# A change to a kernel

A Trainium2 kernel in raw Bass for eight cores. Each change is traced through the code before it is run; then its result is given, and at the end why.

## The inputs

From the reference program:

~~~python
kernel_name = 'mk_sandwich_d1_jaxref_1024_bdba94'
def setup_inputs(seed: int = 0):
    np.random.seed(seed)
    _w = jnp.asarray
    def _L0_attn_setup():
        import jax, jax.numpy as jnp
        import numpy as np
        B, S, H = (8, 2048, 1024)
        key = jax.random.key(seed)
        k1, k2, k3 = jax.random.split(key, 3)
        x = jax.random.normal(k1, (B, S, H), dtype=jnp.float32)
        W_qkv = jax.random.normal(k2, (3 * H, H), dtype=jnp.float32) / np.sqrt(H)
        W_out = jax.random.normal(k3, (H, H), dtype=jnp.float32) / np.sqrt(H)
        return {'x': x, 'W_qkv': W_qkv, 'W_out': W_out}
    _L0_attn_in = _L0_attn_setup()
    def _L0_ffn_setup():
        import jax, jax.numpy as jnp
        import numpy as np
        NUM_EXPERTS = 8
        TOP_K = 2
        key = jax.random.key(seed)
        ks = jax.random.split(key, 4)
        B, S, H, F = (4, 4096, 1024, 4096)
        x = jax.random.normal(ks[0], (B, S, H), dtype=jnp.float32)
        router_w = jax.random.normal(ks[1], (H, NUM_EXPERTS), dtype=jnp.float32) * 0.02
        w1 = jax.random.normal(ks[2], (H, F), dtype=jnp.float32) * 0.02
        b1 = jnp.zeros((F,), dtype=jnp.float32)
        w2 = jax.random.normal(ks[3], (F, H), dtype=jnp.float32) * 0.02
        b2 = jnp.zeros((H,), dtype=jnp.float32)
        return {'x': x, 'router_w': router_w, 'w1': w1, 'b1': b1, 'w2': w2, 'b2': b2}
    _L0_ffn_in = _L0_ffn_setup()
    _d = {
        "L0_attn_x": _L0_attn_in["x"],
        "L0_attn_W_qkv": _L0_attn_in["W_qkv"],
        "L0_attn_W_out": _L0_attn_in["W_out"],
        "L0_ffn_router_w": _L0_ffn_in["router_w"],
        "L0_ffn_w1": _L0_ffn_in["w1"],
        "L0_ffn_b1": _L0_ffn_in["b1"],
        "L0_ffn_w2": _L0_ffn_in["w2"],
        "L0_ffn_b2": _L0_ffn_in["b2"],
    }
    _x0 = _d["L0_attn_x"]
    _d["L0_attn_x"] = jax.random.normal(jax.random.fold_in(jax.random.key(seed), 1), (4, 4096, 1024), dtype=_x0.dtype)
    del _x0
    return _d
~~~

## The kernel

This version passes the check below.

~~~python
import numpy as np
import ml_dtypes
import concourse.bass as bass
import concourse.mybir as mybir
from concourse.bass_utils import run_bass_kernel_spmd
F32 = mybir.dt.float32
BF16 = mybir.dt.bfloat16
AF = mybir.ActivationFunctionType
ALU = mybir.AluOpType
AX = mybir.AxisListType.X
H = 1024
HC = 8
TQ = 2048
NQT = 16
NQG = 4
TKV = 4096
NKT = 32
FF = 4096
NFC = 32
ENGINES = ("sync", "gpsimd", "vector", "scalar", "tensor")
SEM_OF = {"vector": "vS", "scalar": "sS", "tensor": "tS", "gpsimd": "gS"}
RING = {"sync": ("ySy", 16), "gpsimd": ("yGp", 24)}
SEM_NAMES = (["vS", "sS", "tS", "gS"]
             + [f"ySy{i}" for i in range(16)]
             + [f"yGp{i}" for i in range(24)])
class Queues:
    def __init__(self):
        self.items = {e: [] for e in ENGINES}
        self.count = {n: 0 for n in SEM_NAMES}
        self.issued = {"sync": 0, "gpsimd": 0}
    def put(self, eng, fn, after=(), sig=True):
        name = SEM_OF[eng] if sig else None
        if sig:
            self.count[name] += 1
        self.items[eng].append((tuple(t for t in after if t), fn, name, 1))
        return (name, self.count[name]) if sig else None
    def dma(self, eng, fn, after=()):
        base, size = RING[eng]
        k = self.issued[eng]
        self.issued[eng] += 1
        name = f"{base}{k % size}"
        turn = [(name, self.count[name])] if self.count[name] else []
        self.count[name] += 16
        self.items[eng].append((tuple(t for t in after if t) + tuple(turn),
                                fn, name, 16))
        return (name, self.count[name])
    def now(self, eng):
        n = SEM_OF[eng]
        return (n, self.count[n]) if self.count[n] else None
    def emit(self, block, sems):
        for eng in ENGINES:
            def body(e, items=self.items[eng]):
                seen = {}
                for after, fn, name, inc in items:
                    for s, v in after:
                        if v > seen.get(s, 0):
                            e.wait_ge(sems[s], v)
                            seen[s] = v
                    ins = fn(e)
                    if name is not None:
                        ins.then_inc(sems[name], inc)
            getattr(block, eng)(body)
def build_program():
    nc = bass.Bass("TRN2", target_bir_lowering=False)
    def dram(name, shape, dt, kind="ExternalInput"):
        return nc.dram_tensor(name, shape, dt, kind=kind).ap()
    xo = dram("xo", [TQ, H], F32)
    xr = dram("xr", [TQ, H], F32)
    wq = dram("wq", [H, H], F32)
    wk = dram("wk", [H, H], F32)
    wv = dram("wv", [H, H], F32)
    wo = dram("wo", [H, H], F32)
    w1 = dram("w1", [H, FF], F32)
    w2 = dram("w2", [FF, H], F32)
    b1r = dram("b1r", [128, 32], F32)
    b2t = dram("b2t", [128, H], F32)
    rwr = dram("rwr", [128, 64], F32)
    idb = dram("idb", [128, 128], BF16)
    y = dram("y", [TQ, H], F32, "ExternalOutput")
    qs = dram("qs", [NQT, 128, H], BF16, "Internal")
    x2s = dram("x2s", [NQT, 128, H], F32, "Internal")
    xns = dram("xns", [TQ, H], BF16, "Internal")
    Q = Queues()
    V = lambda fn, after=(), sig=True: Q.put("vector", fn, after, sig)
    A = lambda fn, after=(), sig=True: Q.put("scalar", fn, after, sig)
    G = lambda fn, after=(), sig=True: Q.put("gpsimd", fn, after, sig)
    DS = lambda o, i, after=(): Q.dma(
        "sync", lambda e, o=o, i=i: e.dma_start(o, i), after)
    DG = lambda o, i, after=(): Q.dma(
        "gpsimd", lambda e, o=o, i=i: e.dma_start(o, i), after)
    DT = lambda o, i, after=(): Q.dma(
        "sync", lambda e, o=o, i=i: e.dma_start_transpose(o, i), after)
    def MM(o, l, m, first, last, after=(), sig=False):
        return Q.put("tensor", lambda e, o=o, l=l, m=m, f=first, s=last:
                     e.matmul(o, l, m, start=f, stop=s), after, sig)
    def TP(o, i, after=(), sig=False):
        return Q.put("tensor", lambda e, o=o, i=i:
                     e.transpose(o, i, ident[:, :]), after, sig)
    KB = 1024
    arena = nc.alloc_sbuf_tensor("arena", [128, 212800], mybir.dt.uint8)
    base = nc.sbuf_base - 212800
    def at(name, cols, dt, off):
        return nc.alloc_sbuf_tensor_at(name, [128, cols], dt,
                                       offset=base + off)
    R1, R2 = 0, 64 * KB
    T1, T2, AM, BM = 128 * KB, 144 * KB, 160 * KB, 176 * KB
    ST, QT, SM = 192 * KB, 200 * KB, 204 * KB
    xnT = at("xnT", HC * TKV, BF16, R1)
    stage = [at(f"stage{c}", H + 512, F32, R1 + (48 + 6 * c) * KB)
             for c in range(2)]
    w1b = at("w1b", HC * FF, BF16, R1)
    xn = at("xn", NKT * H, BF16, R2)
    w2b = at("w2b", NFC * H, BF16, R2)
    wqb = at("wqb", HC * H, BF16, T1)
    wkb = at("wkb", HC * H, BF16, T2)
    wvb = at("wvb", HC * H, BF16, T1)
    wob = at("wob", HC * H, BF16, T2)
    am = at("am", HC * H, BF16, AM)
    bm = at("bm", HC * H, BF16, BM)
    qst = [at(f"qst{n}", 4 * H, BF16, o)
           for n, o in enumerate((ST, BM, BM + 8 * KB))]
    pb = [at(f"pb{p}", TKV, BF16, T1 + p * 8 * KB) for p in range(2)]
    pT = [at(f"pT{p}", NKT * 128, BF16, T2 + p * 8 * KB) for p in range(2)]
    xf = [at(f"xf{p}", H, F32, AM + p * 4 * KB) for p in range(3)]
    xnb = [at(f"xnb{p}", H, BF16, AM + 12 * KB + p * 2 * KB) for p in range(2)]
    ub = [at(f"ub{p}", H, BF16, ST + p * 2 * KB) for p in range(2)]
    uT = [at(f"uT{p}", H, BF16, ST + 4 * KB + p * 2 * KB) for p in range(2)]
    qt = [at(f"qt{p}", H, BF16, QT + p * 2 * KB) for p in range(2)]
    x2T = [at(f"x2T{p}", HC * 512, BF16, T1 + p * 8 * KB) for p in range(2)]
    h1 = [at("h1a", 16 * 512, BF16, T2), at("h1b", 16 * 512, BF16, BM)]
    x2r = [at(f"x2r{p}", H, F32, AM + p * 4 * KB) for p in range(2)]
    yt = [at(f"yt{p}", H, F32, AM + 8 * KB + p * 4 * KB) for p in range(2)]
    b2b = at("b2b", H, F32, ST)
    small = [SM]
    def sm(name, cols, dt=F32):
        t = at(name, cols, dt, small[0])
        small[0] += (cols * (4 if dt is F32 else 2) + 31) // 32 * 32
        assert small[0] <= 212800
        return t
    ident = sm("ident", 128, BF16)
    eps = sm("eps", 1)
    mhalf = sm("mhalf", 1)
    b1f = sm("b1f", 32)
    rwb = sm("rwb", 64, BF16)
    st = sm("st", 4 * 12)
    mva = sm("mva", 2 * NKT)
    rsa = sm("rsa", NKT)
    nma = sm("nma", NKT)
    nmx = sm("nmx", 8)
    lsm = sm("lsm", 8)
    esm = sm("esm", 8)
    cfs = sm("cfs", 8)
    lws = sm("lws", 8)
    nmi = sm("nmi", 2)
    lsu = sm("lsu", 2)
    lin = sm("lin", 2)
    st1 = sm("st1", 2 * 12)
    st2 = sm("st2", 2 * 12)
    mv1 = sm("mv1", 2 * 2)
    mv2 = sm("mv2", 2 * 2)
    rs1 = sm("rs1", 2)
    rs2 = sm("rs2", 2)
    nm1 = sm("nm1", 2)
    nm2 = sm("nm2", 2)
    rl = sm("rl", 32)
    rmx = sm("rmx", 4)
    rex = sm("rex", 32)
    rsu = sm("rsu", 4)
    rt8 = sm("rt8", 32)
    rw4 = sm("rw4", 8)
    sc = sm("sc", 2 * 4)
    s2 = sm("s2", 2 * 4)
    ve = sm("ve", 2)
    sr = sm("sr", 2)
    pAll = nc.alloc_psum_tensor("pAll", [128, 4096], F32)
    bank = [pAll[:, b * 512:(b + 1) * 512] for b in range(8)]
    pair = [pAll[:, b * 1024:(b + 1) * 1024] for b in range(4)]
    tbank = [pAll[:, b * 512:(b + 1) * 512].bitcast(BF16) for b in range(8)]
    t_eps = V(lambda e: e.memset(eps[:, :], 1e-5))
    t_mh = V(lambda e: e.memset(mhalf[:, :], -0.5))
    t_q, t_k, t_x = [], [[], []], []
    def fetch_x(t):
        src = xo if t < NQT else xr
        row = (t % NQT) * 128
        t_x.append(DG(xn[:, t * H:(t + 1) * H], src[row:row + 128, :]))
    for c in range(2):
        row = slice(c * 128, (c + 1) * 128)
        f, b = stage[c], c * H
        k = DS(f[:, H:H + 512], wk[row, 0:512])
        q = DS(f[:, 0:H], wq[row, :])
        t_k[0].append(V(lambda e, f=f, b=b: e.tensor_copy(
            wkb[:, b:b + 512], f[:, H:H + 512]), [k]))
        t_q.append([V(lambda e, f=f, b=b, h=h: e.tensor_copy(
            wqb[:, b + h:b + h + 512], f[:, h:h + 512]), [q])
            for h in (0, 512)])
    t_id = DS(ident[:, :], idb[:, :])
    t_b1 = DS(b1f[:, :], b1r[:, :])
    for c in range(2, HC):
        row = slice(c * 128, (c + 1) * 128)
        q = DG(wqb[:, c * H:(c + 1) * H], wq[row, :])
        t_q.append([q, q])
        t_k[0].append(DG(wkb[:, c * H:c * H + 512], wk[row, 0:512]))
    for c in range(HC):
        row = slice(c * 128, (c + 1) * 128)
        t_k[1].append(DG(wkb[:, c * H + 512:(c + 1) * H], wk[row, 512:H]))
    for t in range(NQT):
        fetch_x(t)
    t_xT = [None] * NKT
    def keys(t):
        return xnT[:, t * H:(t + 1) * H].rearrange("p (c k) -> p c k", c=HC)
    def keys4(t, c):
        return xnT[:, t * H:(t + 4) * H].rearrange(
            "p (t c k) -> p c t k", t=4, c=HC)[:, c]
    t_ln = [None] * NKT
    t_rs = {}
    units = [[t] for t in range(8)] + [[t, t + 1] for t in range(8, NKT, 2)]
    def columns(u, buf):
        t = units[u]
        return buf[:, t[0]:t[-1] + 1]
    def moments(u):
        t = units[u]
        return mva[:, 2 * t[0]:2 * t[-1] + 2].rearrange("p (t k) -> p t k",
                                                        k=2)
    def stats_x(u):
        agg = []
        for t in units[u]:
            s = (t % 4) * 12
            xt = xn[:, t * H:(t + 1) * H]
            a = V(lambda e, s=s, xt=xt: e.bn_stats(st[:, s:s + 6],
                                                   xt[:, 0:512]), [t_x[t]])
            b = V(lambda e, s=s, xt=xt: e.bn_stats(st[:, s + 6:s + 12],
                                                   xt[:, 512:1024]))
            agg.append(V(lambda e, s=s, t=t: e.bn_aggr(
                mva[:, 2 * t:2 * t + 2], st[:, s:s + 12]), [a, b]))
        mv, r = moments(u), columns(u, rsa)
        a = A(lambda e: e.activation(r, mv[:, :, 1], AF.Ln, bias=eps[:, 0:1]),
              agg + [t_eps])
        t_rs[u] = A(lambda e: e.activation(r, r, AF.Exp, scale=-0.5), [a])
    def apply_x(u):
        mv, r, m = moments(u), columns(u, rsa), columns(u, nma)
        a = V(lambda e: e.scalar_tensor_tensor(m, mv[:, :, 0], -1.0, r,
                                               ALU.mult, ALU.mult), [t_rs[u]])
        for t in units[u]:
            xt = xn[:, t * H:(t + 1) * H]
            t_ln[t] = V(lambda e, xt=xt, t=t: e.tensor_scalar(
                xt, xt, rsa[:, t:t + 1], nma[:, t:t + 1], ALU.mult, ALU.add),
                [a])
            if t >= NQT:
                t_xT[t] = DT(keys(t), xt, [t_ln[t]])
    units_done = [0]
    applied = [0]
    def norm_apply():
        if applied[0] < units_done[0]:
            apply_x(applied[0])
            applied[0] += 1
    def norm_next():
        u = units_done[0]
        stats_x(u)
        if applied[0] < u:
            norm_apply()
        units_done[0] += 1
    free = {}
    def transpose_x(t):
        b = 6 + t % 2
        for j in range(HC):
            tok = TP(tbank[b][:, j * 128:(j + 1) * 128],
                     xn[:, t * H + j * 128:t * H + (j + 1) * 128],
                     [t_ln[t], t_id, free[b]] if j == 0 else (), j == HC - 1)
        dst = keys(t)
        src = tbank[b].rearrange("p (c t) -> p c t", c=HC)
        t_xT[t] = free[b] = A(lambda e: e.copy(dst, src), [tok])
    t_am = [[None] * HC, [None] * HC]
    def am_part(i, half, c, b, aft):
        return MM(bank[b], wqb[:, c * H + i * 128:c * H + (i + 1) * 128],
                  wkb[:, c * H + half * 512:c * H + (half + 1) * 512],
                  c == 0, c == HC - 1, aft, c == HC - 1)
    def am_out(i, half, b, done):
        o = am[:, i * H + half * 512:i * H + (half + 1) * 512]
        if half == 1 or i % 2 == 0:
            t = A(lambda e: e.mul(o, bank[b], 0.03125), [done])
        else:
            t = V(lambda e: e.tensor_scalar(o, bank[b], 0.03125, None,
                                            ALU.mult), [done])
        t_am[half][i] = free[b] = t
    for c in range(HC):
        for i in range(HC):
            tok = am_part(i, 0, c, i, [t_q[c][i // 4], t_k[0][c]])
            if c == HC - 1:
                am_out(i, 0, i, tok)
    norm_next()
    norm_next()
    for c in range(HC):
        for i in range(4):
            aft = [t_k[1][c]] if i == 0 else []
            if c == 0:
                aft.append(free[i])
            tok = am_part(i, 1, c, i, aft)
            if c == HC - 1:
                am_out(i, 1, i, tok)
    for i in range(4, HC):
        b = i if i < 6 else i - 6
        for c in range(HC):
            tok = am_part(i, 1, c, b, [free[b]] if c == 0 else ())
        if i == 4:
            norm_next()
            transpose_x(0)
            am_out(i, 1, b, tok)
        elif i == 5:
            norm_next()
            norm_apply()
            am_out(i, 1, b, tok)
            transpose_x(1)
        elif i == 6:
            am_out(i, 1, b, tok)
            transpose_x(2)
            transpose_x(3)
            norm_next()
        else:
            am_out(i, 1, b, tok)
    t_amm = tok
    t_v, t_o = [], []
    for c in range(0, HC, 2):
        t_v.append(DG(
            wvb[:, c * H:(c + 2) * H].rearrange("p (c o) -> p c o", c=2),
            wv[c * 128:(c + 2) * 128, :].rearrange("(c p) o -> p c o", p=128),
            [t_amm]))
        t_o.append(DG(
            wob[:, c * H:(c + 2) * H].rearrange("p (c o) -> p c o", c=2),
            wo[c * 128:(c + 2) * 128, :].rearrange("(c p) o -> p c o", p=128),
            [t_amm]))
    for t in range(NQT, NKT):
        fetch_x(t)
    t_rw = DG(rwb[:, :], rwr[:, :])
    t_qt, t_s = {}, {}
    def load_q(i):
        t_qt[i] = DS(qt[i % 2][:, :], qs[i],
                     [t_qs[i], t_s.get((i - 2, 3))])
    t_qs = [None] * NQT
    rot = [2]
    def next_free():
        b = rot[0] % 6
        rot[0] += 1
        return b
    def project_q(g, j, toks):
        b = next_free()
        for i in range(HC):
            aft = []
            if i == 0:
                aft = [free[b]] + t_xT[4 * g:4 * g + 4]
            if g == 0 and j % 4 == 0:
                aft.append(t_am[j // 4][i])
            tok = MM(bank[b], am[:, i * H + j * 128:i * H + (j + 1) * 128],
                     keys4(4 * g, i),
                     i == 0, i == HC - 1, aft, i == HC - 1)
        o = qst[g % 3][:, :].rearrange("p (k j t) -> p k j t", k=4,
                                       j=HC)[:, :, j]
        s = bank[b].rearrange("p (k t) -> p k t", k=4)
        war = t_qs[4 * (g - 3)] if g >= 3 else None
        free[b] = A(lambda e: e.copy(o, s), [tok, war])
        toks.append(free[b])
    t_bm = []
    def form_b(n):
        hc, half = n // 2, n % 2
        b = next_free()
        for c in range(HC):
            aft = [free[b]] if c == 0 else []
            if n == 0:
                aft += [t_v[c // 2], t_o[c // 2]]
            tok = MM(bank[b], wvb[:, c * H + hc * 128:c * H + (hc + 1) * 128],
                     wob[:, c * H + half * 512:c * H + (half + 1) * 512],
                     c == 0, c == HC - 1, aft, c == HC - 1)
        o = bm[:, hc * H + half * 512:hc * H + (half + 1) * 512]
        free[b] = A(lambda e: e.copy(o, bank[b]), [tok, t_qs[4], t_qs[8]])
        t_bm.append(free[b])
    norm_at = {0: (0, 1, 2, 6), 1: (0, 3, 6), 3: (1, 3, 5, 7)}
    for g in range(NQG):
        toks = []
        for j in range(HC):
            for k in norm_at.get(g, ()):
                if k == j:
                    norm_next()
            if g == 2 and j == 0:
                norm_apply()
            project_q(g, j, toks)
            for k, at_j in enumerate((1, 3, 5, 6) if g == 0
                                     else (0, 2, 4, 6)):
                if g < 3 and j == at_j:
                    transpose_x(4 * (g + 1) + k)
        d = DS(qs[4 * g:4 * g + 4].rearrange("k p f -> p k f"),
               qst[g % 3][:, :].rearrange("p (k f) -> p k f", k=4), toks)
        for k in range(4):
            t_qs[4 * g + k] = d
        if g == 1:
            load_q(0)
            load_q(1)
    for n in range(16):
        if n in (2, 4, 6, 8):
            norm_next()
        elif n == 9:
            norm_apply()
        form_b(n)
    t_bmm = Q.now("tensor")
    t_xf = {}
    t_exp, t_cf, t_resc, t_pT = {}, {}, {}, {}
    t_rows = []
    t_ctx, t_ub, t_uT, t_out = {}, {}, {}, {}
    t_x2, t_x2s, t_xnb, t_xns = {}, {}, {}, {}
    t_rstd = {}
    pair_free = {}
    out_free = [free[6], free[7]]
    def load_x(i):
        t_xf[i] = DG(xf[i % 3][:, :], xo[i * 128:(i + 1) * 128, :],
                     [t_x2s.get(i - 3), t_xnb.get(i - 3), t_qs[NQT - 1]])
    def scores(i, c):
        p = i % 2
        pr = c % 2
        aft = [t_qt[i]]
        if i == 0:
            aft += t_xT[8 * c:8 * c + 8]
        if i == 0 and c < 2:
            aft += [free[2 * pr], free[2 * pr + 1]]
        else:
            aft.append(pair_free[pr])
        for j in range(HC):
            for hf in range(2):
                k = c * 1024 + hf * 512
                tok = MM(bank[2 * pr + hf], qt[p][:, j * 128:(j + 1) * 128],
                         keys4(k // 128, j),
                         j == 0, j == HC - 1,
                         aft if j == 0 and hf == 0 else (),
                         j == HC - 1 and hf == 1)
        t_s[(i, c)] = tok
        n = nmx[:, p * 4 + c:p * 4 + c + 1]
        mx = V(lambda e: e.tensor_reduce(n, pair[pr], AX, ALU.max,
                                         negate=True),
               [tok, t_cf.get(i - 2)])
        o = pb[p][:, c * 1024:(c + 1) * 1024]
        l = lsm[:, p * 4 + c:p * 4 + c + 1]
        pair_free[pr] = t_exp[(i, c)] = A(
            lambda e: e.activation(o, pair[pr], AF.Exp, bias=n, accum_out=l),
            [mx, t_bmm, t_cf.get(i - 2), t_pT.get(i - 2)])
    def softmax_tail(i):
        p = i % 2
        sl = slice(p * 4, p * 4 + 4)
        nm_, l_, e_, c_, w_ = (x[:, sl] for x in (nmx, lsm, esm, cfs, lws))
        mi, su, li = (x[:, p:p + 1] for x in (nmi, lsu, lin))
        a = V(lambda e: e.tensor_reduce(mi, nm_, AX, ALU.min),
              [t_exp[(i, 3)]])
        a = A(lambda e: e.activation(e_, nm_, AF.Exp, bias=mi, scale=-1.0),
              [a])
        a = V(lambda e: e.tensor_tensor(w_, e_, l_, ALU.mult), [a])
        a = V(lambda e: e.reduce_sum(su, w_, axis=AX), [a])
        a = V(lambda e: e.reciprocal(li, su), [a])
        t_cf[i] = V(lambda e: e.tensor_scalar(c_, e_, li, None, ALU.mult),
                    [a])
    def rescale(i):
        p = i % 2
        t_resc[i] = []
        for c in range(4):
            o = pb[p][:, c * 1024:(c + 1) * 1024]
            t_resc[i].append(V(lambda e, o=o, c=c: e.tensor_scalar(
                o, o, cfs[:, p * 4 + c:p * 4 + c + 1], None, ALU.mult),
                [t_cf[i]]))
    def transpose_p(i):
        p = i % 2
        t_pT[i] = DT(pT[p][:, :].rearrange("p (b q) -> p b q", q=128),
                     pb[p][:, :], t_resc[i] + [t_ctx.get(i - 2), t_bmm])
    def context(i):
        p = i % 2
        for kb in range(NKT):
            for hf in range(2):
                aft = []
                if hf == 0 and kb == 0:
                    aft = [t_pT[i], t_ub.get(i - 1)]
                    if i == 0:
                        aft += [free[4], free[5]]
                tok = MM(bank[4 + hf], pT[p][:, kb * 128:(kb + 1) * 128],
                         xn[:, kb * H + hf * 512:kb * H + (hf + 1) * 512],
                         kb == 0, kb == NKT - 1, aft,
                         hf == 1 and (kb == NKT - 1 or
                                      i == NQT - 1 and kb % 4 == 3))
                if i == NQT - 1 and hf == 1 and kb % 4 == 3:
                    t_rows.append(tok)
        t_ctx[i] = tok
    def copy_u(i):
        o = ub[i % 2][:, :]
        t_ub[i] = A(lambda e: e.copy(o, pair[2]),
                    [t_ctx[i], t_uT.get(i - 2), t_qs[NQT - 1]])
    def transpose_u(i):
        p = i % 2
        t_uT[i] = DT(uT[p][:, :].rearrange("p (b q) -> p b q", q=128),
                     ub[p][:, :], [t_ub[i], t_out.get(i - 2)])
    def out_proj(i):
        p = i % 2
        for j in range(HC):
            for hf in range(2):
                aft = []
                if j == 0 and hf == 0:
                    aft = [t_uT[i]] + out_free
                    if i == 0:
                        aft += t_bm
                tok = MM(bank[6 + hf], uT[p][:, j * 128:(j + 1) * 128],
                         bm[:, j * H + hf * 512:j * H + (hf + 1) * 512],
                         j == 0, j == HC - 1, aft, j == HC - 1 and hf == 1)
        t_out[i] = tok
    def rstd_gp(i, mv, r, after):
        p = i % 2
        a = V(lambda e: e.tensor_scalar(ve[:, p:p + 1],
                                        mv[:, 2 * p + 1:2 * p + 2], 1e-5,
                                        None, ALU.add), after)
        return G(lambda e: e.tensor_tensor(r, ve[:, p:p + 1], mhalf[:, :],
                                           ALU.pow), [a, t_mh])
    def norm_small(i, src, stt, mv, rs, nm, after):
        p = i % 2
        s = p * 12
        a = V(lambda e: e.bn_stats(stt[:, s:s + 6], src[:, 0:512]), after)
        b = V(lambda e: e.bn_stats(stt[:, s + 6:s + 12], src[:, 512:1024]))
        a = V(lambda e: e.bn_aggr(mv[:, 2 * p:2 * p + 2], stt[:, s:s + 12]),
              [a, b])
        r = rs[:, p:p + 1]
        if i >= NQT - 3:
            a = rstd_gp(i, mv, r, [a])
        else:
            a = A(lambda e: e.activation(r, mv[:, 2 * p + 1:2 * p + 2], AF.Ln,
                                         bias=eps[:, 0:1]), [a])
            a = A(lambda e: e.activation(r, r, AF.Exp, scale=-0.5), [a])
        return V(lambda e: e.scalar_tensor_tensor(
            nm[:, p:p + 1], mv[:, 2 * p:2 * p + 1], -1.0, r,
            ALU.mult, ALU.mult), [a])
    def finish_a(i):
        p = i % 2
        x = xf[i % 3][:, :]
        a = norm_small(i, pair[3], st1, mv1, rs1, nm1, [t_out[i]])
        if i >= NQT - 3:
            a = V(lambda e: e.tensor_scalar(x, x, nm1[:, p:p + 1], None,
                                            ALU.add), [a, t_xf[i]])
        else:
            a = A(lambda e: e.activation(x, x, AF.Identity,
                                         bias=nm1[:, p:p + 1]),
                  [a, t_xf[i]])
        t_x2[i] = V(lambda e: e.scalar_tensor_tensor(
            x, pair[3], rs1[:, p:p + 1], x, ALU.mult, ALU.add), [a])
        out_free[:] = [t_x2[i]]
        t_x2s[i] = DG(x2s[i], x, [t_x2[i]])
    def finish_b(i):
        p = i % 2
        x = xf[i % 3][:, :]
        o = xnb[p][:, :]
        a = norm_small(i, x, st2, mv2, rs2, nm2, [t_x2[i]])
        if i >= NQT - 3:
            t_xnb[i] = V(lambda e: e.tensor_scalar(
                o, x, rs2[:, p:p + 1], nm2[:, p:p + 1], ALU.mult, ALU.add),
                [a, t_xns.get(i - 2)])
        else:
            t_xnb[i] = A(lambda e: e.activation(
                o, x, AF.Identity, bias=nm2[:, p:p + 1],
                scale=rs2[:, p:p + 1]), [a, t_xns.get(i - 2)])
        t_xns[i] = DG(xns[i * 128:(i + 1) * 128, :], o, [t_xnb[i]])
    t_x2T, t_w1, t_w2, t_f1 = {}, [], [], {}
    def load_x2T(g):
        war = [t_pT[NQT - 2 + g]] + t_w2[5:6] if g < 2 else [t_f1[(g - 2, NFC - 1)]]
        t_x2T[g] = DT(x2T[g % 2][:, :].rearrange("p (c t) -> p c t", t=512),
                      xns[g * 512:(g + 1) * 512, :],
                      [t_xns[4 * g + k] for k in range(4)] + war)
    def load_w1(n, after):
        t_w1.append(DG(
            w1b[:, n * 4096:(n + 1) * 4096].rearrange(
                "p (c f) -> p c f", c=HC),
            w1[:, n * 512:(n + 1) * 512].rearrange("(c p) f -> p c f", p=128),
            [t_s[(NQT - 1, n // 2)], after]))
    def load_w2():
        for n in range(8):
            t_w2.append(DG(
                w2b[:, n * 4 * H:(n + 1) * 4 * H].rearrange(
                    "p (c o) -> p c o", c=4),
                w2[n * 512:(n + 1) * 512, :].rearrange("(c p) o -> p c o",
                                                       p=128),
                [t_rows[n]]))
    load_x(0)
    load_x(1)
    for c in range(4):
        scores(0, c)
    softmax_tail(0)
    rescale(0)
    transpose_p(0)
    for i in range(NQT - 1):
        last = i == NQT - 2
        if i >= 1:
            copy_u(i - 1)
            transpose_u(i - 1)
        if last:
            load_x2T(0)
        scores(i + 1, 0)
        scores(i + 1, 1)
        scores(i + 1, 2)
        if i >= 1 and not last:
            out_proj(i - 1)
            finish_a(i - 1)
        scores(i + 1, 3)
        if i + 2 < NQT:
            load_q(i + 2)
        if i >= 1 and not last:
            finish_b(i - 1)
        if i + 2 < NQT:
            load_x(i + 2)
        softmax_tail(i + 1)
        rescale(i + 1)
        context(i)
        transpose_p(i + 1)
    t_h1, t_f2, t_y, t_ys, t_x2r, t_s2 = ({} for _ in range(6))
    f_free = {0: t_exp[(NQT - 1, 2)], 1: t_exp[(NQT - 1, 2)],
              2: t_exp[(NQT - 1, 3)], 3: t_exp[(NQT - 1, 3)]}
    o_free = {}
    t_b2 = None
    slot = [0]
    def next_bank():
        b = slot[0] % 4
        slot[0] += 1
        return b
    def ffn1(g, fc):
        b = next_bank()
        aft = [f_free[b], t_w1[fc // 4], t_x2T[g]]
        for j in range(HC):
            f = fc // 4 * 4096 + j * 512 + fc % 4 * 128
            tok = MM(bank[b], w1b[:, f:f + 128],
                     x2T[g % 2][:, j * 512:(j + 1) * 512],
                     j == 0, j == HC - 1, aft if j == 0 else (), j == HC - 1)
        t_f1[(g, fc)] = tok
        return lambda: gelu(g, fc, b, tok)
    def gelu(g, fc, b, tok):
        o = h1[fc // 16][:, (fc % 16) * 512:(fc % 16 + 1) * 512]
        war = []
        if g == 0:
            war = [t_ctx[NQT - 2] if fc < 8 else t_ctx[NQT - 1]
                   if fc < 16 else t_out[NQT - 1]]
        f_free[b] = t_h1[(g, fc)] = A(
            lambda e: e.activation(o, bank[b], AF.Gelu_apprx_tanh,
                                   bias=b1f[:, fc:fc + 1]),
            [tok, t_b1] + war)
    def router(g):
        q = g % 2
        b = next_bank()
        for k in range(4):
            for j in range(HC):
                tok = MM(bank[b][:, k * 8:(k + 1) * 8],
                         x2T[q][:, j * 512 + k * 128:j * 512 + (k + 1) * 128],
                         rwb[:, j * 8:(j + 1) * 8], j == 0, j == HC - 1,
                         [f_free[b], t_rw] if k == 0 and j == 0 else (),
                         k == 3 and j == HC - 1)
        v4 = lambda x: x.rearrange("p (t k) -> p t k", k=8)
        wide = lambda x: x.unsqueeze(2).to_broadcast([128, 4, 8])
        lg, ex = v4(rl[:, :]), v4(rex[:, :])
        a = V(lambda e: e.tensor_reduce(rmx[:, :], v4(bank[b][:, 0:32]), AX,
                                        ALU.max), [tok, t_s2.get(g - 1)])
        a = V(lambda e: e.tensor_tensor(lg, v4(bank[b][:, 0:32]),
                                        wide(rmx[:, :]), ALU.subtract), [a])
        f_free[b] = a
        a = A(lambda e: e.activation(rex[:, :], rl[:, :], AF.Exp), [a])
        a = V(lambda e: e.tensor_reduce(rsu[:, :], ex, AX, ALU.add), [a])
        a = V(lambda e: e.reciprocal(rsu[:, :], rsu[:, :]), [a])
        a = V(lambda e: e.tensor_tensor(lg, ex, wide(rsu[:, :]), ALU.mult),
              [a])
        tops = []
        for k in range(4):
            tops.append(V(lambda e, k=k: e.max(rt8[:, k * 8:(k + 1) * 8],
                                               rl[:, k * 8:(k + 1) * 8]), [a]))
        t8 = v4(rt8[:, :])
        a = V(lambda e: e.tensor_tensor(rsu[:, :], t8[:, :, 0], t8[:, :, 1],
                                        ALU.add), tops)
        a = V(lambda e: e.reciprocal(rsu[:, :], rsu[:, :]), [a])
        a0 = V(lambda e: e.tensor_tensor(rw4[:, 0:4], t8[:, :, 0], rsu[:, :],
                                         ALU.mult), [a])
        a1 = V(lambda e: e.tensor_tensor(rw4[:, 4:8], t8[:, :, 1], rsu[:, :],
                                         ALU.mult), [a])
        s = sc[:, q * 4:(q + 1) * 4]
        z = s2[:, q * 4:(q + 1) * 4]
        a = V(lambda e: e.tensor_tensor(s, rw4[:, 0:4], rw4[:, 4:8], ALU.add),
              [a0, a1])
        t_s2[g] = V(lambda e: e.tensor_tensor(z, s, s, ALU.mult), [a])
    def ffn2_part(g, k, pr, fc, hf):
        aft = [t_h1[(g, fc)]]
        if g == 0:
            aft.append(t_w2[fc // 4])
        if fc == 0:
            aft.append(o_free.get(pr))
            if pr < 2:
                aft += [f_free[2 * pr], f_free[2 * pr + 1]]
        l = h1[fc // 16][:, (fc % 16) * 512 + k * 128:
                         (fc % 16) * 512 + (k + 1) * 128]
        return MM(bank[2 * pr + hf], l,
                  w2b[:, fc * H + hf * 512:fc * H + (hf + 1) * 512],
                  fc == 0, fc == NFC - 1, aft, fc == NFC - 1)
    def ffn2(g, ks, prs):
        for fc in range(NFC):
            for k, pr in zip(ks, prs):
                for hf in range(2):
                    t_f2[(4 * g + k, hf)] = ffn2_part(g, k, pr, fc, hf)
    def ffn2_by_halves(g, k, pr):
        for hf in range(2):
            for fc in range(NFC):
                t_f2[(4 * g + k, hf)] = ffn2_part(g, k, pr, fc, hf)
    def load_x2r(t):
        war = [t_y.get(t - 2)]
        if t < 2:
            war += [t_x2s[13 + x] for x in range(3)] + [t_xnb[15]]
        t_x2r[t] = DG(x2r[t % 2][:, :], x2s[t], war + [t_x2s[t]])
    def finish_y(g, k, pr, cuts=(0, 1024)):
        t = 4 * g + k
        p = t % 2
        x, o = x2r[p], yt[p]
        parts = [slice(a, b) for a, b in zip(cuts[:-1], cuts[1:])]
        war = [t_x2s[15], t_xns[15], t_xns[14]] if t < 2 else t_ys[t - 2]
        s = p * 12
        st_done = []
        for n, c in enumerate(parts):
            a = V(lambda e, c=c: e.tensor_tensor(
                o[:, c], pair[pr][:, c], b2b[:, c], ALU.add),
                [t_f2[(t, (c.stop - 1) // 512)], t_b2] + war)
            for h in range(c.start // 512, c.stop // 512):
                st_done.append(V(lambda e, h=h: e.bn_stats(
                    st1[:, s + 6 * h:s + 6 * h + 6],
                    o[:, h * 512:(h + 1) * 512]), [a]))
        o_free[pr] = a
        if pr < 2:
            f_free[2 * pr] = f_free[2 * pr + 1] = a
        a = V(lambda e: e.bn_aggr(mv1[:, 2 * p:2 * p + 2], st1[:, s:s + 12]),
              st_done)
        mean, var = mv1[:, 2 * p:2 * p + 1], mv1[:, 2 * p + 1:2 * p + 2]
        q = (g % 2) * 4 + k
        v_, r_, n_ = (x_[:, p:p + 1] for x_ in (ve, sr, nm1))
        a = V(lambda e: e.tensor_scalar(v_, var, s2[:, q:q + 1], 1e-5,
                                        ALU.mult, ALU.add), [a, t_s2[g]])
        a = G(lambda e: e.tensor_tensor(rs1[:, p:p + 1], v_, mhalf[:, :],
                                        ALU.pow), [a, t_mh])
        centred = []
        if len(parts) > 1:
            centred = [V(lambda e, c=c: e.tensor_scalar(
                o[:, c], o[:, c], mean, None, ALU.subtract), st_done)
                for c in parts]
        a = V(lambda e: e.tensor_scalar(r_, rs1[:, p:p + 1], sc[:, q:q + 1],
                                        None, ALU.mult), [a])
        if not centred:
            t_n = V(lambda e: e.scalar_tensor_tensor(
                n_, mean, -1.0, r_, ALU.mult, ALU.mult), [a])
            a = A(lambda e: e.activation(x[:, :], x[:, :], AF.Identity,
                                         bias=n_), [t_n, t_x2r[t]])
        t_ys[t] = []
        for c in parts:
            t_y[t] = V(lambda e, c=c: e.scalar_tensor_tensor(
                o[:, c], o[:, c], r_, x[:, c], ALU.mult, ALU.add),
                [a, t_x2r[t]] + centred)
            t_ys[t].append(DS(y[t * 128:(t + 1) * 128, c], o[:, c],
                              [t_y[t]]))
    for n, after in enumerate([None] + [t_x2T[0]] * 3 + [t_pT[NQT - 1]] * 4):
        load_w1(n, after)
    copy_u(NQT - 2)
    transpose_u(NQT - 2)
    out_proj(NQT - 3)
    finish_a(NQT - 3)
    finish_b(NQT - 3)
    for fc in range(6):
        ffn1(0, fc)()
    context(NQT - 1)
    load_w2()
    copy_u(NQT - 1)
    transpose_u(NQT - 1)
    out_proj(NQT - 2)
    finish_a(NQT - 2)
    finish_b(NQT - 2)
    for fc in range(6, 16):
        ffn1(0, fc)()
    held = [ffn1(0, fc) for fc in (16, 17, 18)]
    out_proj(NQT - 1)
    for h in held:
        h()
    finish_a(NQT - 1)
    finish_b(NQT - 1)
    t_b2 = DS(b2b[:, :], b2t[:, :], [t_out[NQT - 1], t_uT[NQT - 1]])
    o_free = {2: t_ub[NQT - 1], 3: t_x2[NQT - 1]}
    for g in range(4):
        if g + 1 < 4:
            load_x2T(g + 1)
        when = 29 if g == 0 else 22
        for fc in range(19 if g == 0 else 0, when):
            ffn1(g, fc)()
        router(g)
        for fc in range(when, NFC):
            ffn1(g, fc)()
        load_x2r(4 * g)
        load_x2r(4 * g + 1)
        if g == 0:
            ffn2(0, (0, 1), (2, 3))
            for k in range(2):
                finish_y(0, k, 2 + k)
                load_x2r(k + 2)
            for k in (2, 3):
                ffn2(0, (k,), (k - 2,))
                finish_y(0, k, k - 2)
            continue
        for k in range(4):
            pr = 2 + k % 2
            if g == 3 and k == 3:
                ffn2_by_halves(g, k, pr)
                finish_y(g, k, pr, (0, 512, 1024))
            else:
                ffn2(g, (k,), (pr,))
                finish_y(g, k, pr)
            if k < 2:
                load_x2r(4 * g + k + 2)
    ends = [(n, v) for n, v in Q.count.items() if n[0] == "y" and v]
    Q.put("sync", lambda e: e.nop(), ends, sig=False)
    sems = {n: nc.alloc_semaphore(n) for n in SEM_NAMES}
    with nc.Block("init") as b0:
        for n, eng in enumerate(ENGINES):
            def clear(e, own=SEM_NAMES[n::len(ENGINES)]):
                for s in own:
                    e.sem_clear(sems[s])
            getattr(b0, eng)(clear)
    with nc.Block() as block:
        Q.emit(block, sems)
    return nc
def _prep_inputs(L0_attn_x, L0_attn_W_qkv, L0_attn_W_out, L0_ffn_router_w,
                 L0_ffn_w1, L0_ffn_b1, L0_ffn_w2, L0_ffn_b2):
    f32 = np.float32
    x = np.ascontiguousarray(np.asarray(L0_attn_x, dtype=f32))
    Wqkv = np.asarray(L0_attn_W_qkv, dtype=f32)
    Wout = np.asarray(L0_attn_W_out, dtype=f32)
    rw = np.asarray(L0_ffn_router_w, dtype=f32)
    w1 = np.ascontiguousarray(np.asarray(L0_ffn_w1, dtype=f32))
    w2 = np.ascontiguousarray(np.asarray(L0_ffn_w2, dtype=f32))
    b1 = np.asarray(L0_ffn_b1, dtype=f32)
    b2 = np.asarray(L0_ffn_b2, dtype=f32)
    wq_ = np.ascontiguousarray(Wqkv[0::3, :])
    wk_ = np.ascontiguousarray(Wqkv[1::3, :])
    wv_ = np.ascontiguousarray(Wqkv[2::3, :])
    wo_ = np.ascontiguousarray(Wout.T)
    b1r = np.ascontiguousarray(b1.reshape(32, 128).T)
    b2t = np.ascontiguousarray(np.broadcast_to(b2, (128, H)))
    rwr = np.ascontiguousarray(rw.reshape(8, 128, 8).transpose(1, 0, 2)
                               .reshape(128, 64))
    idb = np.eye(128, dtype=ml_dtypes.bfloat16)
    shared = dict(wq=wq_, wk=wk_, wv=wv_, wo=wo_, w1=w1, w2=w2,
                  b1r=b1r, b2t=b2t, rwr=rwr, idb=idb)
    in_maps = []
    for c in range(8):
        b, h = c // 2, c % 2
        m = dict(shared)
        m["xo"] = np.ascontiguousarray(x[b, h * TQ:(h + 1) * TQ, :])
        m["xr"] = np.ascontiguousarray(x[b, (1 - h) * TQ:(2 - h) * TQ, :])
        in_maps.append(m)
    return in_maps
def kernel(L0_attn_x, L0_attn_W_qkv, L0_attn_W_out, L0_ffn_router_w,
           L0_ffn_w1, L0_ffn_b1, L0_ffn_w2, L0_ffn_b2):
    in_maps = _prep_inputs(L0_attn_x, L0_attn_W_qkv, L0_attn_W_out,
                           L0_ffn_router_w, L0_ffn_w1, L0_ffn_b1,
                           L0_ffn_w2, L0_ffn_b2)
    nc = build_program()
    res = run_bass_kernel_spmd(nc, in_maps, core_ids=list(range(8)))
    out = np.empty((4, 4096, 1024), dtype=np.float32)
    for c in range(8):
        b, h = c // 2, c % 2
        out[b, h * TQ:(h + 1) * TQ, :] = res.results[c]["y"]
    return out
~~~

## The check

Each version is built for the chip and then run in the instruction-level simulator with its race detector on. The run must end, and the outputs must be finite and agree with the reference within bounds. A version can fail by a data race, a semaphore race, a deadlock, NaN or inf, wrong values, a read of memory that it has not written, or a refusal by the build. The simulator fills memory that was never written with NaN and refuses most reads of bytes that still belong to an earlier tile.

## Change 1, to the kernel above

~~~diff
--- before.py
+++ after.py
@@ -106,8 +106,6 @@
     T1, T2, AM, BM = 128 * KB, 144 * KB, 160 * KB, 176 * KB
     ST, QT, SM = 192 * KB, 200 * KB, 204 * KB
     xnT = at("xnT", HC * TKV, BF16, R1)
-    stage = [at(f"stage{c}", H + 512, F32, R1 + (48 + 6 * c) * KB)
-             for c in range(2)]
     w1b = at("w1b", HC * FF, BF16, R1)
     xn = at("xn", NKT * H, BF16, R2)
     w2b = at("w2b", NFC * H, BF16, R2)
@@ -178,32 +176,25 @@
     tbank = [pAll[:, b * 512:(b + 1) * 512].bitcast(BF16) for b in range(8)]
     t_eps = V(lambda e: e.memset(eps[:, :], 1e-5))
     t_mh = V(lambda e: e.memset(mhalf[:, :], -0.5))
+    t_tab = A(lambda e: e.activation(rex[:, 0:1], eps[:, 0:1], AF.Ln),
+              [t_eps])
     t_q, t_k, t_x = [], [[], []], []
     def fetch_x(t):
         src = xo if t < NQT else xr
         row = (t % NQT) * 128
         t_x.append(DG(xn[:, t * H:(t + 1) * H], src[row:row + 128, :]))
-    for c in range(2):
-        row = slice(c * 128, (c + 1) * 128)
-        f, b = stage[c], c * H
-        k = DS(f[:, H:H + 512], wk[row, 0:512])
-        q = DS(f[:, 0:H], wq[row, :])
-        t_k[0].append(V(lambda e, f=f, b=b: e.tensor_copy(
-            wkb[:, b:b + 512], f[:, H:H + 512]), [k]))
-        t_q.append([V(lambda e, f=f, b=b, h=h: e.tensor_copy(
-            wqb[:, b + h:b + h + 512], f[:, h:h + 512]), [q])
-            for h in (0, 512)])
     t_id = DS(ident[:, :], idb[:, :])
     t_b1 = DS(b1f[:, :], b1r[:, :])
-    for c in range(2, HC):
+    for c in range(HC):
         row = slice(c * 128, (c + 1) * 128)
-        q = DG(wqb[:, c * H:(c + 1) * H], wq[row, :])
-        t_q.append([q, q])
+        t_q.append(DG(wqb[:, c * H:(c + 1) * H], wq[row, :]))
         t_k[0].append(DG(wkb[:, c * H:c * H + 512], wk[row, 0:512]))
     for c in range(HC):
         row = slice(c * 128, (c + 1) * 128)
         t_k[1].append(DG(wkb[:, c * H + 512:(c + 1) * H], wk[row, 512:H]))
-    for t in range(NQT):
+        if c == 3:
+            fetch_x(0)
+    for t in range(1, NQT):
         fetch_x(t)
     t_xT = [None] * NKT
     def keys(t):
@@ -284,10 +275,9 @@
         t_am[half][i] = free[b] = t
     for c in range(HC):
         for i in range(HC):
-            tok = am_part(i, 0, c, i, [t_q[c][i // 4], t_k[0][c]])
+            tok = am_part(i, 0, c, i, [t_q[c], t_k[0][c]] if i == 0 else ())
             if c == HC - 1:
                 am_out(i, 0, i, tok)
-    norm_next()
     norm_next()
     for c in range(HC):
         for i in range(4):
@@ -297,25 +287,26 @@
             tok = am_part(i, 1, c, i, aft)
             if c == HC - 1:
                 am_out(i, 1, i, tok)
+    norm_apply()
     for i in range(4, HC):
         b = i if i < 6 else i - 6
         for c in range(HC):
             tok = am_part(i, 1, c, b, [free[b]] if c == 0 else ())
         if i == 4:
+            transpose_x(0)
             norm_next()
-            transpose_x(0)
             am_out(i, 1, b, tok)
         elif i == 5:
+            am_out(i, 1, b, tok)
+            norm_next()
+        elif i == 6:
+            am_out(i, 1, b, tok)
+            transpose_x(1)
+        else:
             norm_next()
             norm_apply()
-            am_out(i, 1, b, tok)
-            transpose_x(1)
-        elif i == 6:
-            am_out(i, 1, b, tok)
             transpose_x(2)
             transpose_x(3)
-            norm_next()
-        else:
             am_out(i, 1, b, tok)
     t_amm = tok
     t_v, t_o = [], []
@@ -358,6 +349,11 @@
         war = t_qs[4 * (g - 3)] if g >= 3 else None
         free[b] = A(lambda e: e.copy(o, s), [tok, war])
         toks.append(free[b])
+    def store_q(g, toks):
+        d = DS(qs[4 * g:4 * g + 4].rearrange("k p f -> p k f"),
+               qst[g % 3][:, :].rearrange("p (k f) -> p k f", k=4), toks)
+        for k in range(4):
+            t_qs[4 * g + k] = d
     t_bm = []
     def form_b(n):
         hc, half = n // 2, n % 2
@@ -372,7 +368,7 @@
         o = bm[:, hc * H + half * 512:hc * H + (half + 1) * 512]
         free[b] = A(lambda e: e.copy(o, bank[b]), [tok, t_qs[4], t_qs[8]])
         t_bm.append(free[b])
-    norm_at = {0: (0, 1, 2, 6), 1: (0, 3, 6), 3: (1, 3, 5, 7)}
+    norm_at = {0: (0, 1, 2, 4, 6), 1: (0, 3, 6), 3: (1, 3, 5, 7)}
     for g in range(NQG):
         toks = []
         for j in range(HC):
@@ -386,10 +382,8 @@
                                      else (0, 2, 4, 6)):
                 if g < 3 and j == at_j:
                     transpose_x(4 * (g + 1) + k)
-        d = DS(qs[4 * g:4 * g + 4].rearrange("k p f -> p k f"),
-               qst[g % 3][:, :].rearrange("p (k f) -> p k f", k=4), toks)
-        for k in range(4):
-            t_qs[4 * g + k] = d
+        if g < 3:
+            store_q(g, toks)
         if g == 1:
             load_q(0)
             load_q(1)
@@ -400,6 +394,7 @@
             norm_apply()
         form_b(n)
     t_bmm = Q.now("tensor")
+    store_q(3, toks)
     t_xf = {}
     t_exp, t_cf, t_resc, t_pT = {}, {}, {}, {}
     t_rows = []
@@ -413,12 +408,15 @@
                      [t_x2s.get(i - 3), t_xnb.get(i - 3), t_qs[NQT - 1]])
     def scores(i, c):
         p = i % 2
-        pr = c % 2
+        wide = i in (1, NQT - 1) and c == 2
+        pr = 3 if wide else c % 2
         aft = [t_qt[i]]
         if i == 0:
             aft += t_xT[8 * c:8 * c + 8]
         if i == 0 and c < 2:
             aft += [free[2 * pr], free[2 * pr + 1]]
+        elif wide:
+            aft += out_free
         else:
             aft.append(pair_free[pr])
         for j in range(HC):
@@ -439,6 +437,8 @@
         pair_free[pr] = t_exp[(i, c)] = A(
             lambda e: e.activation(o, pair[pr], AF.Exp, bias=n, accum_out=l),
             [mx, t_bmm, t_cf.get(i - 2), t_pT.get(i - 2)])
+        if wide:
+            out_free[:] = [t_exp[(i, c)]]
     def softmax_tail(i):
         p = i % 2
         sl = slice(p * 4, p * 4 + 4)
@@ -583,33 +583,27 @@
     softmax_tail(0)
     rescale(0)
     transpose_p(0)
-    for i in range(NQT - 1):
-        last = i == NQT - 2
+    for i in range(NQT - 3):
         if i >= 1:
             copy_u(i - 1)
             transpose_u(i - 1)
-        if last:
-            load_x2T(0)
         scores(i + 1, 0)
         scores(i + 1, 1)
         scores(i + 1, 2)
-        if i >= 1 and not last:
+        if i >= 1:
             out_proj(i - 1)
             finish_a(i - 1)
         scores(i + 1, 3)
-        if i + 2 < NQT:
-            load_q(i + 2)
-        if i >= 1 and not last:
+        load_q(i + 2)
+        if i >= 1:
             finish_b(i - 1)
-        if i + 2 < NQT:
-            load_x(i + 2)
+        load_x(i + 2)
         softmax_tail(i + 1)
         rescale(i + 1)
         context(i)
         transpose_p(i + 1)
     t_h1, t_f2, t_y, t_ys, t_x2r, t_s2 = ({} for _ in range(6))
-    f_free = {0: t_exp[(NQT - 1, 2)], 1: t_exp[(NQT - 1, 2)],
-              2: t_exp[(NQT - 1, 3)], 3: t_exp[(NQT - 1, 3)]}
+    f_free = {}
     o_free = {}
     t_b2 = None
     slot = [0]
@@ -655,7 +649,8 @@
         a = V(lambda e: e.tensor_tensor(lg, v4(bank[b][:, 0:32]),
                                         wide(rmx[:, :]), ALU.subtract), [a])
         f_free[b] = a
-        a = A(lambda e: e.activation(rex[:, :], rl[:, :], AF.Exp), [a])
+        a = A(lambda e: e.activation(rex[:, :], rl[:, :], AF.Exp),
+              [a, t_tab])
         a = V(lambda e: e.tensor_reduce(rsu[:, :], ex, AX, ALU.add), [a])
         a = V(lambda e: e.reciprocal(rsu[:, :], rsu[:, :]), [a])
         a = V(lambda e: e.tensor_tensor(lg, ex, wide(rsu[:, :]), ALU.mult),
@@ -751,13 +746,40 @@
                 [a, t_x2r[t]] + centred)
             t_ys[t].append(DS(y[t * 128:(t + 1) * 128, c], o[:, c],
                               [t_y[t]]))
-    for n, after in enumerate([None] + [t_x2T[0]] * 3 + [t_pT[NQT - 1]] * 4):
-        load_w1(n, after)
-    copy_u(NQT - 2)
-    transpose_u(NQT - 2)
-    out_proj(NQT - 3)
-    finish_a(NQT - 3)
-    finish_b(NQT - 3)
+    e = NQT - 1
+    copy_u(e - 3)
+    transpose_u(e - 3)
+    load_q(e)
+    for c in range(4):
+        scores(e - 1, c)
+    softmax_tail(e - 1)
+    rescale(e - 1)
+    transpose_p(e - 1)
+    load_x2T(0)
+    for c in range(4):
+        scores(e, c)
+    f_free = {b: t_exp[(e, 3)] for b in range(4)}
+    softmax_tail(e)
+    rescale(e)
+    load_w1(0, None)
+    for n in range(1, 4):
+        load_w1(n, t_pT[e - 1])
+    context(e - 2)
+    copy_u(e - 2)
+    transpose_u(e - 2)
+    transpose_p(e)
+    for n in range(4, 8):
+        load_w1(n, t_uT[e - 2])
+    out_proj(e - 3)
+    finish_a(e - 3)
+    finish_b(e - 3)
+    load_x(e)
+    context(e - 1)
+    copy_u(e - 1)
+    transpose_u(e - 1)
+    out_proj(e - 2)
+    finish_a(e - 2)
+    finish_b(e - 2)
     for fc in range(6):
         ffn1(0, fc)()
     context(NQT - 1)
~~~

### Trace

1. Hunks in order.
 - `stage` goes (an alias inside xnT, R1+48 KB up).
 - `t_tab` is a new ScalarE write of `rex[:, 0:1]`. All of wq and wk now arrive by gpsimd DMA, and `fetch_x(0)` moves between the second-half wk loads.
 - The am loop waits only at `i == 0`. The norm and transpose calls around i = 4..7 are reordered.
 - `store_q` is factored out, and group 3 is stored after `form_b`. `norm_at[0]` gains 4.
 - `scores` uses pair 3 (banks 6, 7) for c == 2 when i is 1 or 15.
 - The main loop stops at i = 12, and the tail is written out with `e = 15`. `f_free` changes, and so do the waits of `load_w1`.

2. `t_tab`: eps is written by `t_eps`, which is waited for. Ln(1e-5) is finite. The later Exp into rex waits for `t_tab`. Both operands are fp32 SBUF columns and legal for ScalarE. Closed.

3. Weights: every `t_q[c]` is now one token. Can i = 1..7 read chunk c early? The TensorE queue issues in order, and `[t_q[c], t_k[0][c]] if i == 0` stands before them. In half 1, i = 0 waits for all eight `t_k[1][c]` before i = 4..7 run. Cast DMA is gpsimd's, as the Trainium skill requires in "DMA: Bandwidth & Descriptors". `t_x` is still appended in the order 0, 1..15, so its indices hold. The only readers of stage were the removed vector copies.

4. Norm counters (done, applied). The first `norm_next` gives (1,0) and `norm_apply` gives (1,1), so `t_ln[0]` exists for `transpose_x(0)`. Next come i=4 (2,1), and i=5 (3,2) with unit 1 applied. At i=6, `transpose_x(1)` finds its token. At i=7, `norm_next` gives (4,3) and `norm_apply` gives (4,4), which covers transposes 2 and 3. No token is None.

5. Group 0: j=0 gives (5,4), and j=1 applies 4 before `transpose_x(4)`. j=2 applies 5 before the transpose at j=3, and j=4 applies 6 before the one at j=5. j=6 does the stats of unit 8 and applies 7 before `transpose_x(7)`, leaving (9,8). Group 1 applies units 8, 9, 10 (tiles 8..13), and g=2 applies unit 11. Calls total 4+5+3+4+4 = 20, which equals the 8+12 units. The final apply at n=9 covers unit 19.

6. Banks in the am phase: `transpose_x(0)` takes bank 6 after `free[6]` from `am_out(6,0)`, and `transpose_x(1)` takes bank 7 after `free[7]`. Halves i=6, 7 use banks 0 and 1 with `free`. `t_amm` is the i=7 token, behind every read of wqb and wkb, so wvb and wob may overwrite them. `t_am` is complete before `project_q`.

7. `store_q(3, toks)`: could a reader see None in `t_qs[12..15]`? `form_b` uses only 4 and 8. `load_x`, `copy_u` and `load_q(12..)` are called afterwards. `toks` still names group 3's list, and qst[0] in ST is not overwritten before `copy_u`, which waits for `t_qs[15]`. Closed.

8. Wide scores, i = 1: `out_free` is `[free[6], free[7]]`, taken after the last `transpose_x`, since `next_free` never yields 6 or 7. Afterwards `out_free[:] = [t_exp[(1,2)]]`, and `out_proj(0)` waits for it. `scores(1,3)` uses pair 1 behind `t_exp[(1,1)]`, and `scores(2,0)` uses pair 0 behind `t_exp[(1,0)]`. For i = 15, `out_free` is `[t_x2[11]]`, the last pair 3 read of `finish_a(11)`. `out_proj(12)` then waits for `t_exp[(15,2)]`, which itself waited for the max read.

9. Loop end: trip i = 12 does `copy_u(11)`, scores 13, finish 11, `load_q(14)`, `load_x(14)`, `context(12)` and `transpose_p(13)`. The tail starts with `copy_u(12)`, so none is missed or doubled. `load_q(15)` waits for `t_s[(13,3)]`, the last reader of qt[1].

10. pb and pT: exps of 14 wait for `t_pT[12]`, exps of 15 for `t_pT[13]`. `transpose_p(14)` waits for `t_ctx[12]`. `transpose_p(15)` is called after `context(13)`, so `t_ctx[13]` is present and guards pT[1]. `load_x2T(0)` overwrites pb[0] (8 KB) and waits for `t_pT[14]`. No even tile follows. `t_w2[5:6]` is an empty list there.

11. Contexts 13, 14, 15 wait for `t_ub` 12, 13, 14, all set by then. `transpose_u(13)` waits for `t_out[11]`, 14 for `t_out[12]` and 15 for `t_out[13]`, each called before. This guards uT. ub is guarded by `t_uT[i-2]`.

12. Weights of the FFN: w1b piece n covers key tiles 4n..4n+3, read by scores chunk n//2. `load_w1` keeps `t_s[(15, n // 2)]`, and all four exist. Does dropping `t_pT[15]` expose anything? w1b is exactly 64 KB in R1, away from pb and pT, so that wait only paced the loads.

13. `f_free = {b: t_exp[(e, 3)]}`: banks 0, 1 were last read by exp (15,0), banks 2, 3 by (15,3). ScalarE is strict FIFO and each increment is attached to its instruction, so the latest sS value covers both. The max reads precede their exps. gelu 0..5 writes the first 6 KB of T2 behind `t_ctx[14]`, the last reader of pT[0].

14. xf and small statistics: `load_x(15)` into xf[0] waits for `t_x2s[12]` and `t_xnb[12]`, both made just before. Tile 12 uses the ScalarE path, since `NQT - 3` is 13. Can the gpsimd write of rs2[0] for tile 14 meet ScalarE's read for tile 12? Tile 14's statistics need `t_out[14]`, hence `t_uT[14]`, hence `copy_u(14)`, which stands after `finish_b(12)` on ScalarE. For tile 13 against 11, `copy_u(13)` plays the same part. nm slots follow likewise.

15. Does the local `e = NQT - 1` leak into the lambdas? Each takes `e` as its parameter. Can the queues lock? Every token waited for was created by an earlier call, so call order is itself a valid schedule. The ring turns shift with the DMA counts (four fewer sync, four more gpsimd), but they are computed by `dma`, and the re-timed accesses traced above have token chains of their own.

16. The arithmetic is the same apart from where the first weights are cast. The riskiest new access is scores (15,2) into banks 6 and 7, between `finish_a(11)` and `out_proj(12)`. It is closed by `aft += out_free` before it and `out_free[:] = [t_exp[(i, c)]]` after it. No fault remains open, and a pass is forecast.

Verdict before the run: it passes the check (chance of passing: 92 in 100).

### Result

The version passed the check. It also gave the right result on a Trainium2 chip.

## Why change 1 passed

A near version failed with a data race:

~~~text
PsumBankConflict: PSUM bank conflict (core 0): Activation READ(pAll) and the earlier PE WRITE(pAll) both use PSUM bank 4, partitions 0-31, and nothing orders them: the earlier instruction is PE instruction #2677 and engine Activation is only synchronized with PE instructions through #2640.
Prior Instruction I-6284 :  PE Matmult out=[dt.float32@pAll_set+2048:[[4096, 128], [1, 512]]] in=[dt.bfloat16@xn_45_set+18432:[[32768, 128], [1, 512]], dt.bfloat16@pT1_59_set+2304:[[4096, 128], [1, 128]]] start_tensor_calc=False stop_tensor_calc=False tile_size=(128, 128) tile_position=(0, 0) 
[cut]
~~~

From that version to this one:

~~~diff
--- before.py
+++ after.py
@@ -584,5 +584,5 @@
     rescale(0)
     transpose_p(0)
-    for i in range(NQT - 2):
+    for i in range(NQT - 3):
         if i >= 1:
             copy_u(i - 1)
~~~

The easiest place to break is the hand-over from the shortened loop to the written-out tail. The new loop `for i in range(NQT - 3)` makes 13 trips. The last one, i = 12, does `copy_u(11)` and `context(12)`. The tail opens with `copy_u(e - 3)`, which is tile 12, so `pair[2]` (banks 4 and 5) is copied behind `t_ctx[12]`. `context(e - 2)` then waits for `t_ub[12]` before it overwrites those banks.

With `range(NQT - 2)` there is a trip i = 13, which already runs `copy_u(12)` and `context(13)`. The tail then calls `copy_u(12)` again. Its wait, `t_ctx[12]`, says nothing of `context(13)`, which is writing the same banks.

The message fits. The PE write goes to `pAll` element 2048, bank 4. `xn` +18432 and `pT1` +2304 both give kb = 18, hf = 0, and `pT1` means an odd tile. #2677 is the 37th PE instruction after #2640, which matches 2·18 + 1 matmuls into a context. The message names no tile, but the count does. Before `context(13)` the near version queues 640 PE instructions up to the end of `form_b`, then 15·64 for scores 0 to 14, 13·64 for contexts 0 to 12 and 13·16 for `out_proj` 0 to 12, which is 2640 in all. The write is therefore in the first `context(13)`. The reader is the second `copy_u(12)`: the first one is ordered before that context through `t_ub[12]`, and `copy_u(13)` waits for `t_ctx[13]`.

The deciding rule is the message's: a bank used by two engines needs an order. The Trainium skill's PSUM page says the hardware raises an error for such a collision.

The trace in hindsight. The forecast was right. Step 9 decided it: it laid out trip i = 12, met `copy_u(12)` at the head of the tail and found "none is missed or doubled". The near version doubles that call, along with the rest of trip 13's work. Step 11 supplied the other half, the wait of context 13 for `t_ub` 12. Step 16 ranked scores (15,2) in banks 6 and 7 as the riskiest access, while the near version broke in bank 4. The result settles the simulator's view of the re-timed accesses that step 15 covered only in general words, and the separate chip run gave the right result.

To carry over. When the last trips of a pipelined loop are written out by hand, check that the final trip and the first tail calls meet with each tile's copy out of PSUM made exactly once, before the next tile's matmuls into those banks.
